# A change to a kernel

A Trainium2 kernel in raw Bass. Each change is traced through the code before it is run; then its result is given, and at the end why.

## The inputs

From the reference program:

~~~python
kernel_name = 'mk_perceiver_d1_seqx_r8_4dff60'
~~~

The reference program's inputs, by name, type and shape:

~~~text
x: float32 [64, 64, 128]
ctx_1024: float32 [64, 128, 128]
L0_xattn_Wq: float32 [128, 128]
L0_xattn_bq: float32 [128]
L0_xattn_Wk: float32 [128, 128]
L0_xattn_bk: float32 [128]
L0_xattn_Wv: float32 [128, 128]
L0_xattn_bv: float32 [128]
L0_xattn_Wo: float32 [128, 128]
L0_xattn_bo: float32 [128]
L0_xattn_gamma: float32 [128]
L0_xattn_beta: float32 [128]
L0_attn_Wq: float32 [128, 128]
L0_attn_bq: float32 [128]
L0_attn_Wk: float32 [128, 128]
L0_attn_bk: float32 [128]
L0_attn_Wv: float32 [128, 128]
L0_attn_bv: float32 [128]
L0_attn_Wo: float32 [128, 128]
L0_attn_bo: float32 [128]
L0_ffn_shared_w1: float32 [512, 128]
L0_ffn_shared_w2: float32 [128, 512]
L0_ffn_experts_w1: float32 [8, 512, 128]
L0_ffn_experts_w2: float32 [8, 128, 512]
L0_ffn_gate_w: float32 [8, 128]
~~~

## The kernel

This version passes the check below. Parts that the changes do not touch are left out, as marked.

~~~python
import numpy as np
import concourse.bass as bass
from concourse import mybir
from contextlib import ExitStack
F32 = mybir.dt.float32
F16 = mybir.dt.float16
BF16 = mybir.dt.bfloat16
U32 = mybir.dt.uint32
I32 = mybir.dt.int32
ALU = mybir.AluOpType
ACT = mybir.ActivationFunctionType
AX = mybir.AxisListType
B, S, SK, D = 64, 64, 128, 128
HEADS = 16
HD = D // HEADS
P = 128
EPS = 1e-5
E, HID = 8, 512
# ... lines 19 to 22 left out
NT = B * S // P
HALVES = 16
PAIRS = 2
CB = 4
UNITS = 8
VW = 2 * HD + 1
NE = E + 1
# ... lines 30 to 32 left out
HL = 2
ROWS_B = 2 * HL * HD
PAIR = HEADS // UNITS
GT = 4
# ... lines 37 to 40 left out
BT = 2
BR = BT * P
U_N = GT * P
BU = CH // 2
T = B * S
REGION = T + BR
ROW = D + 2
BLOCKS = -(-((2 * T + E * (BR - 1)) // BR) // 8) * 8
LB = 8
N0 = BEFORE * CH
N1 = N0 + BLOCKS * BU
NU = N1 + (FG - BEFORE) * CH
NOWHERE = 1 << 20
ROWS = ["xbq", "xbk", "xbv", "xbo", "abq", "abk", "abv", "abo", "gamma", "beta"]
MATS = ["xWq", "xWk", "xWv", "xWo", "aWq", "aWk", "aWv", "aWo"]
MISC = [("xnT", 0, 2, 0), ("lg", 0, 0, 0), ("qk", 0, -2, 1),
        ("v2", 1, -2, 0), ("s", 1, -2, 1),
        ("q", 2, 2, 0), ("oT", 2, -1, 1),
# ... lines 59 to 65 stand in the diff
PARTS = ((0, NT - 16), (NT - 16, NT - 8), (NT - 8, NT))
PART_AT = {HALVES - 5: 0, HALVES - 1: 1}
LAST = len(PARTS) - 1
LOOPED = 10
SENT = {HALVES - 5: (0, 0, 0, 0, 0, 0, 1, 1), HALVES - 4: (1,) * 8, HALVES - 3: (1,) * 8, HALVES - 2: (1,) * 8,
        HALVES - 1: (1, 1, 1, 1, 1, 1, 0, 0), HALVES: (2, 2, 2, 1, 0, 0, 3, 0), HALVES + 1: (0, 0, 3, 3, 0, 0, 0, 0)}
# ... lines 72 to 75 left out
WSCALE = 256.0
SLOT_OF = {n: s for n, s, _, _ in MISC}
def valid(h):
    return not isinstance(h, int) or 0 <= h < HALVES
def runs(name, h):
    return valid(h) and (name not in ONCE or isinstance(h, int) and h in PART_AT)
def need(eng, sem, value):
    if not isinstance(value, int) or value > 0:
        eng.wait_ge(sem, value)
def perceiver(nc, x, ctx, mats, rows, sw1, sw2, ew1, ew2, gate_w, out):
    es = ExitStack()
    with es:
        def sb(name, shape, dt=F32):
            return es.enter_context(nc.sbuf_tensor(name, shape, dt))
        def sem(name):
            return es.enter_context(nc.semaphore(name))
        attention = ExitStack()
# ... lines 93 to 100 stand in the diff
        causal = sb("causal", [P, P])
        minus_half = sb("minus_half", [P, 2])
        eps2 = sb("eps2", [P, 2])
        scratch = sb("scratch", [P, 8])
# ... lines 105 to 109 left out
        gate_hi = sb("gate_hi", [P, E], F16)
        gate_lo = sb("gate_lo", [P, E], F16)
        iota8 = sb("iota8", [P, E])
        before = sb("before", [P, P], F16)
        ones16 = sb("ones16", [P, P], F16)
        region = sb("region", [P, E])
        block_no = sb("block_no", [1, BLOCKS + 1])
        block_no_i = sb("block_no_i", [1, BLOCKS + 1], I32)
        fills = sb("fills", [1, T // BR])
        fills_i = sb("fills_i", [1, T // BR], I32)
        upto = sb("upto", [1, E, E])
        padding = sb("padding", [P, BT, ROW])
        wait_mark = sb("wait_mark", [P, 1])
        exp_mark = sb("exp_mark", [P, 1])
        w_in = sb("w_in", [P, 4, CH, P])
        W1_hi = sb("W1_hi", [P, NE * HID], F16)
        W1_lo = sb("W1_lo", [P, NE * HID], F16)
        W2_hi = sb("W2_hi", [P, NE * HID], F16)
        W2_lo = sb("W2_lo", [P, NE * HID], F16)
        lg = sb("lg", [P, NT, E])
# ... lines 130 to 132 left out
        gates = sb("gates", [P, NT, 2])
        second_exp = sb("second_exp", [P, NT])
        chosen = [sb(f"chosen{n}", [P, NT, E], F16) for n in range(2)]
        either = sb("either", [P, NT, E], F16)
# ... lines 137 to 158 left out
        x2n = sb("x2n", [P, 2, D])
# ... lines 160 to 194 left out
        P2 = asb("P2", [P, 2, P])
        P2T = asb("P2T", [P, 2 * P])
        attention.close()
# ... lines 198 to 206 stand in the diff
        results = nc.dram_tensor("results", (2 * T, D), F32).ap()
        q_rows = nc.dram_tensor("q_rows", (2, P, HL, CB * S), F16).ap()
        k_rows = nc.dram_tensor("k_rows", (2, HL, P, HL, CB * SK), F16).ap()
        bank = [es.enter_context(nc.psum_tensor(f"bank{n}", [P, 512], F32)) for n in range(8)]
        T_ps = bank[0:2]
        M_ps = bank[2:4]
        PV_ps = bank[4:6]
        X_ps = bank[6:8]
        XB = {n: X_ps[b] for n, _, _, b in MISC}
        W_ps = bank[2:6]
        G_ps = X_ps[0]
# ... lines 218 to 220 left out
        x_mats_in, a_mats_in = sem("x_mats_in"), sem("a_mats_in")
        rows_in, x_in, ctx_loaded = sem("rows_in"), sem("x_in"), sem("ctx_loaded")
        w_loaded = [sem(f"w_loaded{r}") for r in range(4)]
        gate_loaded, gate_split = sem("gate_loaded"), sem("gate_split")
        consts_pool = sem("consts_pool")
        setup_pe, setup_ev, setup_dve = sem("setup_pe"), sem("setup_ev"), sem("setup_dve")
        mm = {n: sem(f"mm_{n}") for n in SLOT_OF}
        ev = {n: sem(f"ev_{n}") for n in SLOT_OF}
        m_done, max_done = sem("m_done"), sem("max_done")
        t_done, exp_done = sem("t_done"), sem("exp_done")
        v_done, norm_done, norm_step = sem("v_done"), sem("norm_done"), sem("norm_step")
        p_hi_done, p_lo_dve, p_lo_pool = sem("p_hi_done"), sem("p_lo_dve"), sem("p_lo_pool")
        q_hi_ready, k_hi_ready, v_hi_ready = sem("q_hi_ready"), sem("k_hi_ready"), sem("v_hi_ready")
        q_written, k_written, stacked = sem("q_written"), sem("k_written"), sem("stacked")
        zeroed = sem("zeroed")
        LN = ["x", "y", "x1", "x2"]
        stat = {n: sem(f"stat_{n}") for n in LN}
        vpe_done = {n: sem(f"vpe_{n}") for n in LN}
        rstd_done = {n: sem(f"rstd_{n}") for n in LN}
        normed = {n: sem(f"normed_{n}") for n in LN}
# ... lines 241 to 247 stand in the diff
        d_done, y_done = sem("d_done"), sem("y_done")
        picked, placed, padded = sem("picked"), sem("placed"), sem("padded")
        table, tables_ready = sem("table"), sem("tables_ready")
# ... lines 251 to 257 stand in the diff
        stored = sem("stored")
        block = es.enter_context(nc.Block())
        x_v = x.rearrange("(t two) s d -> (two s) t d", two=2)
        out_v = out.rearrange("(t two) s d -> (two s) t d", two=2)
        ctx_v = ctx.rearrange("b k d -> k b d")
        def two_tiles(h):
            return slice(2 * h, 2 * h + 2) if isinstance(h, int) else bass.ds(h * 2, 2)
        def one_tile(h, t):
            return slice(2 * h + t, 2 * h + t + 1) if isinstance(h, int) else bass.ds(h * 2 + t, 1)
        def half_cols(h):
            return slice(2 * P * h, 2 * P * (h + 1)) if isinstance(h, int) else bass.ds(h * (2 * P), 2 * P)
# ... lines 269 to 280 left out
        def weights_at(h, s):
            n = h * UNITS + s - WEIGHTS_FROM if isinstance(h, int) else -1
            slots = (HALVES + 2) * UNITS - WEIGHTS_FROM
            twice = 2 * NE - slots
            if not 0 <= n < slots:
                return range(0)
            n2 = n - (slots - twice)
            return range(n, n + 1) if n2 < 0 else range(slots - twice + 2 * n2, slots - twice + 2 * n2 + 2)
# ... lines 289 to 298 left out
        def bank_free(eng, name, h):
            at = [n for n, *_ in MISC].index(name)
            own = MISC[at][3]
            for back in list(range(at - 1, -1, -1)) + list(range(len(MISC) - 1, at, -1)):
                n, _, rel, b = MISC[back]
# ... lines 304 to 310 left out
        def _(sp):
# ... lines 312 to 314 left out
            def load_x(h):
                tiles = two_tiles(h)
# ... lines 317 to 325 left out
            def stack(h, r):
                sp.wait_ge(q_written, 16 * h + 16)
                sp.wait_ge(k_written, 32 * h + 32)
                need(sp, t_done, UNITS * (h - 1))
                if not isinstance(h, int) or h < 2:
                    sp.wait_ge(zeroed, 2)
                q_from = q_rows[r].rearrange("(h i) l (b q) -> b (i l) h q", i=HD, b=CB)
                k_from = k_rows[r].rearrange("a (h i) l (b k) -> a b (i l) h k", i=HD, b=CB)
                for b in range(CB):
                    for a in range(HL):
                        rows_ = slice(ROWS_B * b + HL * HD * a, ROWS_B * b + HL * HD * a + HL * HD)
                        sp.dma_start(Qs[r][rows_, :, b, :], q_from[b]).then_inc(stacked, 16)
                        sp.dma_start(Ks[r][rows_, :, :], k_from[a, b]).then_inc(stacked, 16)
            def load_ctx(h, r):
                batches = slice(CB * h, CB * h + CB) if isinstance(h, int) else bass.ds(h * CB, CB)
                need(sp, mm["ctxT"], h - 1)
# ... lines 342 to 353 stand in the diff
            load_ctx(0, 0)
            sp.wait_ge(rows_in, 16 * len(ROWS))
            load_mats(4, a_mats_in)
# ... lines 357 to 369 stand in the diff
            sp.wait_ge(tables_ready, 3)
            for e in range(E):
                first = sp.value_load(pad0[0:1, e:e + 1], min_val=0, max_val=E * REGION - BR)
                sp.dma_start(listed[bass.ds(first, BR), :].rearrange("(a p) d -> p a d", p=P),
                             padding[:, :, :]).then_inc(padded, 16)
            sp.wait_ge(padded, 16 * (E + 1))
            sp.wait_ge(listed_done, 16 * 2 * NT)
# ... lines 377 to 387 stand in the diff
            res = results.rearrange("(n t p) d -> p n t d", p=P, n=2)
            for g in range(FG):
                for n in range(2):
                    sp.dma_start(yt[g][:, n, :, :], res[:, n, g * GT:g * GT + GT, :]).then_inc(yt_loaded[g], 16)
            for g in range(FG):
                tiles = slice(g * GT, g * GT + GT)
                sp.wait_ge(routed_added, g + 1)
                if g >= BEFORE:
                    sp.wait_ge(y_done, BEFORE + BLOCKS + g - BEFORE + 1)
                sp.dma_start(out_v[:, tiles, :], x_all[:, tiles, :]).then_inc(stored, 16)
            sp.wait_ge(stored, 16 * FG)
        @block.gpsimd
        def _(pool):
            pool.dma_start(gate_in[:, :], gate_w).then_inc(gate_loaded, 16)
            pool.memset(ident[:, :], 0.0).then_inc(consts_pool, 1)
            pool.memset(causal[:, :], 0.0).then_inc(consts_pool, 1)
            pool.wait_ge(consts_pool, 2)
            pool.affine_select(out=ident[:, :], in_=ident[:, :], compare_op=ALU.not_equal, fill=1.0, base=0,
                               pattern=[[-1, P]], channel_multiplier=1).then_inc(consts_pool, 1)
            pool.affine_select(out=causal[:, :], in_=causal[:, :], compare_op=ALU.is_ge, fill=MASKED, base=0,
                               pattern=[[-1, P]], channel_multiplier=1).then_inc(consts_pool, 1)
            pool.wait_ge(consts_pool, 4)
            pool.memset(causal[S:P, 0:S], MASKED).then_inc(consts_pool, 1)
            pool.wait_ge(consts_pool, 5)
            pool.memset(minus_half[:, :], -0.5).then_inc(consts_pool, 1)
            pool.memset(eps2[:, :], EPS).then_inc(consts_pool, 1)
            def root(n, h):
                i = LN.index(n)
                pool.wait_ge(stat[n], h * 4 + 4)
                need(pool, normed[n], h * 2)
                pool.tensor_tensor(vpe[:, i, :], mv[:, i, :, 1], eps2[:, :], ALU.add).then_inc(vpe_done[n], 1)
                pool.wait_ge(vpe_done[n], h + 1)
                pool.tensor_tensor(rstd[:, i, :], vpe[:, i, :], minus_half[:, :], ALU.pow).then_inc(rstd_done[n], 1)
            def send(part, m):
# ... lines 422 to 428 stand in the diff
                                        in_=rows_of[:, t, n, :], in_offset=None).then_inc(listed_done, 16)
            sends = iter([(part, m) for part, (t0, t1) in enumerate(PARTS) for m in range(2 * (t1 - t0))])
            def send_next():
                send(*next(sends))
            def step(h, r):
                for s in range(UNITS):
# ... lines 435 to 441 left out
                    if s == 4 and valid(h - 1):
                        root("y", h - 1)
                        pool.wait_ge(normed["y"], (h - 1) * 2 + 2)
# ... lines 445 to 458 left out
                    if s == 7 and valid(h):
                        pool.wait_ge(x_in, (h + 1) * 16)
                        need(pool, x1_done, h)
                        pool.tensor_tensor(xb[:, :, :], x_all[:, two_tiles(h), :],
                                           bcast[:, 3:4, :].broadcast_to([P, 2, D]), ALU.add).then_inc(xb_done, 1)
            def setup():
                for r in range(2):
                    pool.memset(V_hi[r][:, :, :, 2 * HD:VW], 1.0).then_inc(consts_pool, 1)
                    pool.memset(V_lo[r][:, :, :, 2 * HD:VW], 0.0).then_inc(consts_pool, 1)
                for e in range(E):
                    pool.memset(iota8[:, e:e + 1], float(e)).then_inc(consts_pool, 1)
                    pool.memset(region[:, e:e + 1], float(e * REGION)).then_inc(consts_pool, 1)
                    pool.memset(upto[:, e, 0:e + 1], 1.0).then_inc(consts_pool, 1)
                    if e < E - 1:
                        pool.memset(upto[:, e, e + 1:E], 0.0).then_inc(consts_pool, 1)
                pool.memset(ones16[:, :], 1.0).then_inc(consts_pool, 1)
                pool.memset(padding[:, :, :], 0.0).then_inc(consts_pool, 1)
                pool.memset(before[:, :], 1.0).then_inc(consts_pool, 1)
                pool.iota(block_no_i[:, :], pattern=[[1, BLOCKS + 1]], base=0, channel_multiplier=0).then_inc(consts_pool, 1)
                pool.iota(fills_i[:, :], pattern=[[BR, T // BR]], base=0, channel_multiplier=0).then_inc(consts_pool, 1)
                for n in range(2):
                    pool.iota(rows_of[:, :, n, D:D + 1].bitcast(I32), pattern=[[P, NT], [0, 1]], base=n * T,
                              channel_multiplier=1).then_inc(consts_pool, 1)
                pool.wait_ge(consts_pool, CONSTS - 4)
                pool.affine_select(out=before[:, :], in_=before[:, :], compare_op=ALU.is_gt, fill=0.0, base=0,
                                   pattern=[[1, P]], channel_multiplier=-1).then_inc(consts_pool, 1)
                pool.memset(padding[:, :, D:D + 1].bitcast(I32), NOWHERE).then_inc(consts_pool, 1)
                pool.tensor_copy(block_no[:, :], block_no_i[:, :]).then_inc(consts_pool, 1)
                pool.tensor_copy(fills[:, :], fills_i[:, :]).then_inc(consts_pool, 1)
                pool.wait_ge(setup_dve, 2)
            pool.wait_ge(consts_pool, 7)
            most_steps(pool, step, setup)
            step(HALVES + 2, 0)
            for _ in range(2 * NT - sum(map(sum, SENT.values()))):
                send_next()
            def scatter(i):
                for b in range(LB):
                    pool.wait_ge(y_done, i * LB + BEFORE + b + 1)
                    need(pool, block_seen, i * LB + b)
# ... lines 498 to 504 stand in the diff
            with pool.Fori(1, BLOCKS // LB) as i:
                scatter(i)
            for g in range(0, FG, 2):
# ... lines 508 to 511 left out
        def _(act):
            for n, v in enumerate(rows):
                act.dma_start(row_in[n:n + 1, :], v.rearrange("(a n) -> a n", a=1)).then_inc(rows_in, 16)
            act.wait_ge(consts_pool, 7)
            act.activation(exp_mark[:, :], eps2[:, 0:1], ACT.Exp)
            act.wait_ge(setup_pe, 1)
            act.activation(WT[:, 0:4, :], T_ps[0][:, :], ACT.Copy).then_inc(setup_ev, 1)
            act.wait_ge(setup_pe, 2)
            act.activation(vec[:, :], T_ps[1][:, 0:len(ROWS) + E], ACT.Copy).then_inc(setup_ev, 1)
# ... lines 521 to 533 left out
            def second_weight(part):
                tiles = slice(*PARTS[part])
# ... lines 536 to 540 left out
            def step(h, r):
                f, a, b, c, d = h + 2, h + 1, h - 1, h - 2, h - 3
                for s in range(UNITS):
# ... lines 544 to 566 left out
                    if s == 2 and valid(f):
                        act.wait_ge(mm["q"], f + 1)
# ... lines 569 to 577 left out
                    if s == 3 and valid(c):
                        act.wait_ge(nbias_done, c + 1)
                        need(act, mm["pT"], c)
                        for t in range(2):
                            act.activation(P2[:, t, :], sm[:, t, :], ACT.Exp, bias=nbias[:, t:t + 1], scale=ASCALE,
# ... lines 583 to 592 stand in the diff
                        act.activation(k_parts[:, 0, :], XB["k"][:, :], ACT.Identity, bias=col("xbk")).then_inc(k_hi_ready, 1)
                    if s == 4 and valid(c):
                        need(act, mm["z"], c)
                        evacuate("pT", c, P2T[:, :], XB["pT"][:, 0:2 * P])
                    if s == 5 and valid(a):
                        act.wait_ge(mm["v"], a + 1)
# ... lines 599 to 607 stand in the diff
                    if beside(h) is not None and s == 2:
                        second_weight(beside(h))
                    for n in weights_at(h, s):
                        weights_hi(n)
            def unit(n, k):
                act.wait_ge(u_done, n + 1)
                need(act, hlo_done, n - RING + 1)
                act.activation(h32[k % RING][:, :], U_ps[k % RING][:, :], ACT.Silu, scale=1.0 / WSCALE).then_inc(silu_done, 1)
# ... lines 616 to 631 stand in the diff
                unit(n, n)
# ... lines 633 to 640 stand in the diff
                routed(i, False)
            routed(BLOCKS // LB - 1, True)
# ... lines 643 to 645 left out
        def _(dve):
            for r in range(2):
                dve.memset(Qs[r][:, :, :, :], 0.0).then_inc(zeroed, 1)
            dve.wait_ge(consts_pool, 4)
            dve.tensor_scalar(neg_ident[:, :], ident[:, :], -1.0, None, ALU.mult).then_inc(setup_dve, 1)
            def setup():
                dve.wait_ge(consts_pool, CONSTS)
                dve.wait_ge(setup_ev, 2)
                dve.tensor_scalar(gate_hi[:, :], gateT, WSCALE, None, ALU.mult).then_inc(gate_split, 1)
# ... lines 655 to 683 left out
            def route(part, stage):
                t0, t1 = PARTS[part]
                nt = t1 - t0
                tiles = slice(t0, t1)
                base = GATE_STEPS * part
# ... lines 689 to 696 left out
                if stage == 1:
                    dve.wait_ge(top_done, logs + nt)
                    dve.tensor_tensor(gates[:, tiles, 0], top[:, tiles, 1], top[:, tiles, 0], ALU.subtract).then_inc(gate_step, 1)
# ... lines 700 to 702 left out
                    dve.tensor_copy(idxf[:, tiles, :], idx[:, tiles, 0:2]).then_inc(gate_step, 1)
                if stage == 2:
                    dve.wait_ge(gate_exp, part + 1)
                    dve.tensor_scalar(gates[:, tiles, 1], second_exp[:, tiles], 1.0, None, ALU.add).then_inc(gate_step, 1)
                    dve.wait_ge(gate_step, base + 3)
                    dve.reciprocal(gates[:, tiles, 0], gates[:, tiles, 1]).then_inc(gate_step, 1)
                    dve.wait_ge(gate_step, base + 4)
                    dve.tensor_tensor(gates[:, tiles, 1], gates[:, tiles, 0], second_exp[:, tiles], ALU.mult).then_inc(gate_step, 1)
                if stage == 3:
                    dve.wait_ge(gate_step, base + 5)
                    for n in range(2):
                        dve.tensor_scalar(rows_of[:, tiles, n, D + 1:D + 2], gates[:, tiles, n:n + 1], 1.0 / WSCALE, None,
                                          ALU.mult).then_inc(gate_step, 1)
                        dve.tensor_tensor(chosen[n][:, tiles, :], iota8[:, :].unsqueeze(1).broadcast_to([P, nt, E]),
                                          idxf[:, tiles, n].unsqueeze(2).broadcast_to([P, nt, E]),
                                          ALU.is_equal).then_inc(gate_step, 1)
                    dve.wait_ge(gate_step, base + 9)
                    dve.tensor_tensor(either[:, tiles, :], chosen[0][:, tiles, :], chosen[1][:, tiles, :],
# ... lines 721 to 725 left out
                if stage == 5:
                    dve.wait_ge(mm["rank"], part + 1)
                    dve.tensor_tensor(row_at[:, tiles, :], R_ps[:, t0 * E:t1 * E].rearrange("p (t e) -> p t e", e=E),
                                      region[:, :].unsqueeze(1).broadcast_to([P, nt, E]), ALU.add).then_inc(ev["rank"], 1)
                    if part == LAST:
                        dve.tensor_copy(load[:, :], R_ps[0:1, NT * E:NT * E + E]).then_inc(table, 1)
                    dve.wait_ge(ev["rank"], part + 1)
# ... lines 733 to 752 left out
            def step(h, r):
                f, a, b, c, d = h + 2, h + 1, h - 1, h - 2, h - 3
                for s in range(UNITS):
# ... lines 756 to 758 left out
                    if valid(hm):
                        dve.wait_ge(m_done, u + 1)
                        need(dve, t_done, u + 1 - 2 * UNITS)
                        slot = (r * UNITS + s + 2) % (2 * UNITS)
# ... lines 763 to 767 left out
                    if s == 1 and valid(c):
                        dve.wait_ge(mm["s"], c + 1)
                        need(dve, p2_done, 2 * c)
                        dve.tensor_tensor(sm[:, :, :], XB["s"][:, 0:2 * P].rearrange("p (t k) -> p t k", k=P),
                                          causal[:, :].unsqueeze(1).broadcast_to([P, 2, P]), ALU.add).then_inc(ev["s"], 1)
# ... lines 773 to 775 left out
                    if s == 1 and valid(c):
                        dve.wait_ge(ev["s"], c + 1)
                        dve.tensor_reduce(smax[:, :], sm[:, :, :], AX.X, ALU.max).then_inc(sm_max, 1)
                        dve.wait_ge(sm_max, c + 1)
                        dve.tensor_scalar(nbias[:, :], smax[:, :], -ASCALE, None, ALU.mult).then_inc(nbias_done, 1)
                    if s == 0 and valid(h + 3):
                        dve.wait_ge(x_in, (h + 4) * 16)
# ... lines 783 to 789 stand in the diff
                        dve.scalar_tensor_tensor(q_parts[:, 1, :], XB["q"][:, 0:2 * P], vec[:, 0:1],
                                                 q_parts[:, 0, :], ALU.add, ALU.subtract).then_inc(ev["q"], 1)
                    if s == 3 and valid(b):
                        dve.wait_ge(mm["y"], b + 1)
                        need(dve, normed["y"], 2 * b)
                        dve.tensor_tensor(yb[:, :, :], XB["y"][:, 0:2 * P].rearrange("p (t k) -> p t k", k=P),
                                          bcast[:, 0:1, :].broadcast_to([P, 2, D]), ALU.add).then_inc(ev["y"], 1)
                        dve.wait_ge(ev["y"], b + 1)
# ... lines 798 to 801 left out
                    if s == 4 and valid(f):
                        dve.wait_ge(k_hi_ready, f + 1)
                        dve.scalar_tensor_tensor(k_parts[:, 1, :], XB["k"][:, :], vec[:, 1:2],
                                                 k_parts[:, 0, :], ALU.add, ALU.subtract).then_inc(ev["k"], 1)
# ... lines 806 to 809 left out
                    if s == 5 and valid(a):
                        dve.wait_ge(v_hi_ready, a + 1)
                        dve.tensor_tensor(V_lo[1 - r][:, :, :, 0:2 * HD].rearrange("p t h w -> p (t h) w"),
                                          XB["v"][:, :].rearrange("p (n w) -> p n w", w=2 * HD),
                                          V_hi[1 - r][:, :, :, 0:2 * HD].rearrange("p t h w -> p (t h) w"),
                                          ALU.subtract).then_inc(ev["v"], 1)
                    if s == 5 and valid(b):
                        dve.wait_ge(x1_done, b + 1)
                        statistics("x1", b, x1[1 - r])
# ... lines 819 to 828 stand in the diff
                        dve.wait_ge(x1b_done, c + 1)
                        for t in range(2):
                            last = dve.scalar_tensor_tensor(x_all[:, one_tile(c, t), :].rearrange("p t d -> p (t d)"),
                                                            XB["z"][:, t * P:t * P + P],
                                                            rrs[:, t:t + 1], x1b[r][:, t, :], ALU.mult, ALU.add)
# ... lines 834 to 839 left out
                        statistics("x2", c, x_all[:, two_tiles(c), :])
                    if beside(h) is not None and s < 6:
                        route(beside(h), s)
                    for n in weights_at(h, s):
                        weights_lo(n)
            def unit(n, k):
                dve.wait_ge(hhi_done, n + 1)
# ... lines 847 to 862 stand in the diff
                tiles = x_all[:, g * GT:g * GT + GT, :]
                dve.scalar_tensor_tensor(tiles, Y_ps[g % 2][:, :].rearrange("p (t d) -> p t d", d=D), 1.0 / WSCALE, tiles,
                                         ALU.mult, ALU.add).then_inc(y_done, 1)
            def routed_in(g):
# ... lines 867 to 873 left out
                dve.wait_ge(y_done, g + 1 + (BLOCKS if g >= BEFORE else 0))
                tiles = x_all[:, g * GT:g * GT + GT, :]
                dve.tensor_tensor(tiles, tiles, buf[:, 0, :, :], ALU.add).then_inc(routed_added, 1)
# ... lines 877 to 884 stand in the diff
                                shared_out(BEFORE - 1)
                            else:
# ... lines 887 to 894 stand in the diff
            most_steps(dve, step, setup)
            shared_before(0, EARLY * CH)
            step(HALVES + 2, 0)
            for stage in range(6):
                route(LAST, stage)
            dve.wait_ge(table, 1)
            dve.tensor_tensor(fill[:, :, :], load[:, :].unsqueeze(2).broadcast_to([1, E, T // BR]),
                              fills[:, :].unsqueeze(1).broadcast_to([1, E, T // BR]), ALU.is_gt).then_inc(table, 1)
            dve.tensor_tensor(pad0[:, :], load[:, :], region[0:1, :], ALU.add).then_inc(tables_ready, 1)
            dve.wait_ge(table, 2)
            dve.tensor_reduce(nblocks[:, :], fill[:, :, :], AX.X, ALU.add).then_inc(table, 1)
            dve.wait_ge(table, 3)
            dve.tensor_tensor(blocks_upto[:, :, :], nblocks[:, :].unsqueeze(1).broadcast_to([1, E, E]), upto[:, :, :],
                              ALU.mult).then_inc(table, 1)
            dve.wait_ge(table, 4)
# ... lines 910 to 946 left out
        def _(pe):
# ... lines 948 to 981 left out
            def shared_bank(name, h, ring):
# ... lines 983 to 1022 left out
                if name == "s":
                    pe.wait_ge(ev["qk"], h + 1)
# ... lines 1025 to 1027 left out
                if name == "pT":
                    pe.wait_ge(p2_done, 2 * h + 2)
                    for t in range(2):
                        last = pe.transpose(x[:, t * P:t * P + P], P2[:, t, :], ident[:, :])
                if name == "z":
                    pe.wait_ge(ev["pT"], h + 1)
# ... lines 1034 to 1048 stand in the diff
                t0, t1 = PARTS[part]
                pe.wait_ge(picked, 2 * part + 2)
                pe.matmul(R_ps[:, t0 * E:t1 * E], before[:, :], either[:, t0:t1, :].rearrange("p t e -> p (t e)"),
                          start=True, stop=False)
                for t in range(t0, t1 - 1):
# ... lines 1054 to 1073 left out
            def step(h, r):
                for s in range(UNITS):
# ... lines 1076 to 1102 left out
                    for back in VALUES_AT[s]:
# ... lines 1104 to 1108 left out
                        if sv == 0:
                            pe.wait_ge(ev["v"], hv + 1)
# ... lines 1111 to 1118 left out
                        last.then_inc(v_done, 1)
                    for name, slot, rel, _ in MISC:
                        if slot == s and runs(name, h + rel):
# ... lines 1122 to 1128 stand in the diff
                            else:
                                shared_bank(name, h + rel, 1 - r if rel % 2 else r)
                    for n in weights_at(h, s):
                        weights(n)
            def up(n, k, w, xx, width):
                need(pe, silu_done, n - RING + 1)
                for c in range(U_N // width):
                    for m, (ww, part) in enumerate(((W1_hi, 0), (W1_hi, 1), (W1_lo, 0))):
                        last = pe.matmul(U_ps[k % RING][:, c * width:c * width + width], ww[:, w(c)], xx[part],
                                         start=(m == 0), stop=(m == 2))
                last.then_inc(u_done, 1)
            def down(n, k, w, y, width, first, end):
                pe.wait_ge(hhi_done, n + 1)
                pe.wait_ge(hlo_done, n + 1)
                chunks, tiles = U_N // width, width // P
                for c in range(chunks):
                    for t in range(tiles):
                        cols = slice(c * width + t * P, c * width + t * P + P)
                        for m, (hh, ww) in enumerate(((h_hi, W2_hi), (h_hi, W2_lo), (h_lo, W2_hi))):
                            last = pe.matmul(y[:, t * D:t * D + D], hh[k % RING][:, cols], ww[:, w(c)],
                                             start=(first and c == 0 and t == 0 and m == 0),
                                             stop=(end and c == chunks - 1 and t == tiles - 1 and m == 2))
                last.then_inc(d_done, 1)
# ... lines 1152 to 1178 stand in the diff
                down(i * (LB * BU) + N0 + b * BU + q, b * BU + q, lambda c: bass.ds(col + (q * BU + c) * P, P),
                     Y_ps[b % 2], BR, q == 0, q == BU - 1)
            def routed(i, end):
                for m in range(LB * BU):
# ... lines 1183 to 1190 stand in the diff
                        routed_up(i, b, q, col[i * LB + b])
                    routed_down(i, m // BU, m % BU, col[i * LB + m // BU])
# ... lines 1193 to 1203 stand in the diff
                        if m == 0:
                            pe.wait_ge(tables_ready, 2)
                        if m % BU == 0:
                            col[m // BU] = weights_of(m // BU)
                        routed_up(0, m // BU, m % BU, col[m // BU])
# ... lines 1209 to 1211 left out
            pe.wait_ge(exp_done, UNITS * HALVES)
            pe.wait_ge(wt_lo, 2 * NE)
            for n in range(AHEAD):
# ... lines 1215 to 1221 stand in the diff
            shared_before(EARLY * CH, N0)
            for i in range(BLOCKS // LB):
                routed(i, i == BLOCKS // LB - 1)
# ... lines 1225 to 1249 left out
~~~

## The check

Each version is built for the chip and then run in the instruction-level simulator with its race detector on. The run must end, and the outputs must be finite and agree with the reference within bounds. A version can fail by a data race, a semaphore race, a deadlock, NaN or inf, wrong values, a read of memory that it has not written, or a refusal by the build. The simulator fills memory that was never written with NaN and refuses most reads of bytes that still belong to an earlier tile.

## Change 1, to the kernel above

~~~diff
--- before.py
+++ after.py
@@ -59,7 +59,6 @@
         ("ctxT", 3, 2, 0), ("y", 3, -1, 1),
         ("k", 4, 2, 0), ("rank", 4, 0, 0), ("pT", 4, -2, 1),
         ("v", 5, 1, 1), ("z", 5, -2, 0),
-        ("x2T", 6, -3, 1),
         ("x1T", 7, -1, 1)]
 ONCE = ("lg", "rank")
 GATE_STEPS = 9
@@ -93,8 +92,7 @@
         def asb(name, shape, dt=F32):
             return attention.enter_context(nc.sbuf_tensor(name, shape, dt))
         x_all = sb("x_all", [P, NT, D])
-        x2T_hi = sb("x2T_hi", [P, NT * P], F16)
-        x2T_lo = sb("x2T_lo", [P, NT * P], F16)
+        x2T = sb("x2T", [P, HL, NT * P], F16)
         rows_of = sb("rows_of", [P, NT, 2, ROW])
         ident = sb("ident", [P, P])
         neg_ident = sb("neg_ident", [P, P], BF16)
@@ -198,9 +196,8 @@
         h32 = [sb(f"h32_{r}", [P, U_N]) for r in range(RING)]
         h_hi = [sb(f"h_hi{r}", [P, U_N], F16) for r in range(RING)]
         h_lo = [sb(f"h_lo{r}", [P, U_N], F16) for r in range(RING)]
-        xrow = [sb(f"xrow{r}", [P, BT, ROW]) for r in range(LB)]
-        xT_hi = [sb(f"xT_hi{r}", [P, BR], F16) for r in range(2)]
-        xT_lo = [sb(f"xT_lo{r}", [P, BR], F16) for r in range(2)]
+        row_info = [sb(f"row_info{r}", [P, BT, 2]) for r in range(LB)]
+        xT = [sb(f"xT{r}", [P, HL, BR], F16) for r in range(LB)]
         y_sb = [sb(f"y_sb{r}", [P, BT, D]) for r in range(RING)]
         yt = [sb(f"yt{g}", [P, 2, GT, D]) for g in range(FG)]
         listed = nc.dram_tensor("listed", (E * REGION + BR, ROW), F32).ap()
@@ -241,7 +238,7 @@
         xb_done, yg_done, x1_done, x1b_done = sem("xb_done"), sem("yg_done"), sem("x1_done"), sem("x1b_done")
         x2_done = ev["z"]
         sm_max, nbias_done, p2_done, rrs_done = sem("sm_max"), sem("nbias_done"), sem("p2_done"), sem("rrs_done")
-        x2T_hi_done = sem("x2T_hi_done")
+        x2_hi_done, x2T_in, rows_copied = sem("x2_hi_done"), sem("x2T_in"), sem("rows_copied")
         wt_pe, wt_hi, wt_lo = sem("wt_pe"), sem("wt_hi"), sem("wt_lo")
         top_done, gate_step, gate_exp = sem("top_done"), sem("gate_step"), sem("gate_exp")
         u_done, silu_done, hhi_done, hlo_done = sem("u_done"), sem("silu_done"), sem("hhi_done"), sem("hlo_done")
@@ -251,7 +248,6 @@
         row_step, rows_full, block_seen = sem("row_step"), sem("rows_full"), sem("block_seen")
         listed_done = sem("listed_done")
         loaded = [sem(f"loaded{r}") for r in range(LB)]
-        xT_pe, xT_hi_done, xT_lo_done = sem("xT_pe"), sem("xT_hi_done"), sem("xT_lo_done")
         scattered = [sem(f"scattered{r}") for r in range(RING)]
         yt_loaded = [sem(f"yt_loaded{g}") for g in range(FG)]
         yt_summed, odd_summed, routed_added = sem("yt_summed"), sem("odd_summed"), sem("routed_added")
@@ -342,12 +338,29 @@
                 need(sp, ctx_loaded, 16 * h)
                 sp.dma_start(ctx_in[:, r, :, :],
                              ctx_v[:, batches, :]).then_inc(ctx_loaded, 16)
+            def x2_rows(h):
+                sp.wait_ge(rows_full, h + 1)
+                need(sp, x2T_in, 32 * h)
+                need(sp, rows_copied, 16 * h)
+                for t in range(2 * h, 2 * h + 2):
+                    sp.dma_start_transpose(x2T[:, :, t * P:t * P + P], rows_of[:, t, 0, 0:D].bitcast(F16)).then_inc(x2T_in, 16)
+                sp.dma_start(rows_of[:, 2 * h:2 * h + 2, 1, 0:D],
+                             rows_of[:, 2 * h:2 * h + 2, 0, 0:D]).then_inc(rows_copied, 16)
+            def load_weight(n):
+                e = n // 2
+                w = ((ew1, ew2)[n % 2][e] if e < E else (sw1, sw2)[n % 2])
+                need(sp, wt_pe, n - 3)
+                sp.dma_start(w_in[:, n % 4, :, :],
+                             w.rearrange("(c p) d -> p c d", p=P) if n % 2 == 0 else w.rearrange("d (c h) -> d c h", h=P)
+                             ).then_inc(w_loaded[n % 4], 16)
             def turn(h, r):
                 if valid(h + 2):
                     load_x(h + 2)
                 if valid(h + 1):
                     load_ctx(h + 1, 1 - r)
                 write_parts(h, r)
+                if valid(h - 5):
+                    x2_rows(h - 5)
                 stack(h, r)
             load_x(0)
             load_mats(0, x_mats_in)
@@ -357,13 +370,15 @@
             load_x(1)
             for h in range(HALVES):
                 turn(h, h % 2)
-            for n in range(2 * NE):
-                e = n // 2
-                w = ((ew1, ew2)[n % 2][e] if e < E else (sw1, sw2)[n % 2])
-                need(sp, wt_pe, n - 3)
-                sp.dma_start(w_in[:, n % 4, :, :],
-                             w.rearrange("(c p) d -> p c d", p=P) if n % 2 == 0 else w.rearrange("d (c h) -> d c h", h=P)
-                             ).then_inc(w_loaded[n % 4], 16)
+            for n in range(4):
+                load_weight(n)
+            for h in range(HALVES - 2, HALVES + 3):
+                for slot in range(UNITS):
+                    if slot == 3:
+                        x2_rows(h - 3)
+                    for n in weights_at(h, slot):
+                        if n + 4 < 2 * NE:
+                            load_weight(n + 4)
             sp.wait_ge(consts_pool, CONSTS)
             sp.dma_start(listed[E * REGION:E * REGION + BR, :].rearrange("(a p) d -> p a d", p=P),
                          padding[:, :, :]).then_inc(padded, 16)
@@ -377,11 +392,13 @@
             def fetch(i):
                 for b in range(LB):
                     need(sp, scattered[b % RING], i * (32 * LB // RING) + 32 * (b // RING - 1))
+                    if i > 0:
+                        sp.wait_ge(u_done, i * (LB * BU) + N0 + (b + 1 - LB) * BU)
                     first = sp.value_load(row0[0:1, one(i * LB + b)], min_val=0, max_val=E * REGION)
-                    sp.dma_start(xrow[b][:, :, :], listed[bass.ds(first, BR), :].rearrange("(a p) d -> p a d", p=P)
+                    sp.dma_start_transpose(xT[b][:, :, :], listed[bass.ds(first, BR), 0:D].bitcast(F16)).then_inc(loaded[b], 16)
+                    sp.dma_start(row_info[b][:, :, :], listed[bass.ds(first, BR), D:ROW].rearrange("(a p) d -> p a d", p=P)
                                  ).then_inc(loaded[b], 16)
-            fetch(0)
-            with sp.Fori(1, BLOCKS // LB) as i:
+            for i in range(BLOCKS // LB):
                 fetch(i)
             for r in range(RING):
                 sp.wait_ge(scattered[r], 32 * (BLOCKS // RING))
@@ -422,7 +439,7 @@
                 t0, t1 = PARTS[part]
                 n, t = m // (t1 - t0), t0 + m % (t1 - t0)
                 if m == 0:
-                    pool.wait_ge(rows_full, t1 // 2)
+                    pool.wait_ge(rows_copied, 16 * (t1 // 2))
                 if t == t0:
                     pool.wait_ge(placed, 2 * part + 1 + n)
                 pool.indirect_dma_start(out=listed[:, :], out_offset=bass.IndirectOffsetOnAxis(ap=row_no[:, n, t:t + 1], axis=0),
@@ -498,7 +515,7 @@
                     pool.tensor_tensor(wait_mark[:, :], eps2[:, 0:1], eps2[:, 0:1], ALU.add).then_inc(block_seen, 1)
                     for t in range(BT):
                         pool.indirect_dma_start(out=results[:, :],
-                                                out_offset=bass.IndirectOffsetOnAxis(ap=xrow[b][:, t, D:D + 1].bitcast(U32), axis=0),
+                                                out_offset=bass.IndirectOffsetOnAxis(ap=row_info[b][:, t, 0:1].bitcast(U32), axis=0),
                                                 in_=y_sb[b % RING][:, t, :], in_offset=None,
                                                 bounds_check=2 * T - 1, oob_is_err=False).then_inc(scattered[b % RING], 16)
             scatter(0)
@@ -583,10 +600,7 @@
                                            accum_out=rs[:, t:t + 1]).then_inc(p2_done, 1)
                     if s == 3 and valid(d):
                         act.wait_ge(normed["x2"], 2 * d + 2)
-                        for t in range(2):
-                            last = act.activation(rows_of[:, one_tile(d, t), :, 0:D].rearrange("p t n d -> p (t n) d"),
-                                                  x2n[:, t:t + 1, :].broadcast_to([P, 2, D]), ACT.Copy)
-                        last.then_inc(rows_full, 1)
+                        act.activation(rows_of[:, two_tiles(d), 0, 0:D // 2].bitcast(F16), x2n[:, :, :], ACT.Copy).then_inc(x2_hi_done, 1)
                     if s == 4 and valid(f):
                         act.wait_ge(mm["k"], f + 1)
                         need(act, k_written, 32 * f)
@@ -599,9 +613,6 @@
                         need(act, v_done, UNITS * (a - 1))
                         act.activation(V_hi[1 - r][:, :, :, 0:2 * HD].rearrange("p t h w -> p (t h) w"),
                                        XB["v"][:, :].rearrange("p (n w) -> p n w", w=2 * HD), ACT.Copy).then_inc(v_hi_ready, 1)
-                    if s == 6 and valid(d):
-                        act.wait_ge(mm["x2T"], d + 1)
-                        act.activation(x2T_hi[:, half_cols(d)], XB["x2T"][:, 0:2 * P], ACT.Copy).then_inc(x2T_hi_done, 1)
                     if s == 7 and valid(b):
                         need(act, mm["v2"], b)
                         evacuate("x1T", b, x1T_sb[:, :], XB["x1T"][:, 0:2 * P])
@@ -616,16 +627,9 @@
                 act.wait_ge(silu_done, n + 1)
                 need(act, d_done, n - RING + 1)
                 act.activation(h_hi[k % RING][:, :], h32[k % RING][:, :], ACT.Copy).then_inc(hhi_done, 1)
-            def block_in(j, b):
-                act.wait_ge(xT_pe, j + 1)
-                if not isinstance(j, int) or j > 1:
-                    act.wait_ge(u_done, j * BU + (N0 - 2 * BU + BU))
-                act.activation(xT_hi[b % 2][:, :], X_ps[b % 2][:, 0:BR], ACT.Copy).then_inc(xT_hi_done, 1)
             def routed(i, end):
                 for b in range(LB):
                     for q in range(BU):
-                        if q == 0 and not (end and b == LB - 1):
-                            block_in(i * LB + b + 1, b + 1)
                         unit(i * (LB * BU) + N0 + b * BU + q, b * BU + q)
             most_steps(act, step, setup)
             for n in range(EARLY * CH):
@@ -633,8 +637,6 @@
             step(HALVES + 2, 0)
             second_weight(LAST)
             for n in range(EARLY * CH, N0):
-                if n == N0 - BU:
-                    block_in(0, 0)
                 unit(n, n)
             routed(0, False)
             with act.Fori(1, BLOCKS // LB - 1) as i:
@@ -783,7 +785,6 @@
                         statistics("x", h + 3, x_all[:, two_tiles(h + 3), :])
                     if s == 2 and valid(d):
                         need(dve, rows_full, d)
-                        need(dve, mm["x2T"], d)
                         normalise("x2", d, x_all[:, two_tiles(d), :], x2n)
                     if s == 2 and valid(f):
                         dve.wait_ge(q_hi_ready, f + 1)
@@ -819,10 +820,11 @@
                     if s == 6 and valid(b):
                         need(dve, mm["x1T"], b)
                         normalise("x1", b, x1[1 - r], x1n)
-                    if s == 6 and valid(d):
-                        dve.wait_ge(x2T_hi_done, d + 1)
-                        dve.tensor_tensor(x2T_lo[:, half_cols(d)], XB["x2T"][:, 0:2 * P],
-                                          x2T_hi[:, half_cols(d)], ALU.subtract).then_inc(ev["x2T"], 1)
+                    if s == 3 and valid(d):
+                        dve.wait_ge(x2_hi_done, d + 1)
+                        dve.tensor_tensor(rows_of[:, two_tiles(d), 0, D // 2:D].bitcast(F16), x2n[:, :, :],
+                                          rows_of[:, two_tiles(d), 0, 0:D // 2].bitcast(F16),
+                                          ALU.subtract).then_inc(rows_full, 1)
                     if s == 6 and valid(c):
                         dve.wait_ge(mm["z"], c + 1)
                         dve.wait_ge(rrs_done, c + 1)
@@ -847,16 +849,12 @@
                 need(dve, d_done, n - RING + 1)
                 dve.tensor_tensor(h_lo[k % RING][:, :], h32[k % RING][:, :], h_hi[k % RING][:, :],
                                   ALU.subtract).then_inc(hlo_done, 1)
-            def block_in(j, b):
-                dve.wait_ge(xT_hi_done, j + 1)
-                dve.tensor_tensor(xT_lo[b % 2][:, :], X_ps[b % 2][:, 0:BR], xT_hi[b % 2][:, :],
-                                  ALU.subtract).then_inc(xT_lo_done, 1)
             def block_out(i, b):
                 dve.wait_ge(d_done, i * (LB * BU) + N0 + b * BU + BU)
                 need(dve, scattered[b % RING], i * (32 * LB // RING) + 32 * (b // RING))
                 for t in range(BT):
                     last = dve.tensor_scalar(y_sb[b % RING][:, t, :], Y_ps[b % 2][:, t * D:t * D + D],
-                                             xrow[b][:, t, D + 1:D + 2], None, ALU.mult)
+                                             row_info[b][:, t, 1:2], None, ALU.mult)
                 last.then_inc(y_done, 1)
             def shared_out(g):
                 dve.wait_ge(d_done, (g + 1) * CH if g < BEFORE else N1 + (g - BEFORE + 1) * CH)
@@ -877,8 +875,6 @@
             def routed(i, first, end):
                 for b in range(LB):
                     for q in range(BU):
-                        if q == 0 and not (end and b == LB - 1):
-                            block_in(i * LB + b + 1, b + 1)
                         unit(i * (LB * BU) + N0 + b * BU + q, b * BU + q)
                         if q == BU - 1:
                             if first and b == 0:
@@ -887,8 +883,6 @@
                                 block_out(i if b else i - 1, (b - 1) % LB)
             def shared_before(first, end):
                 for n in range(first, end):
-                    if n == N0 - BU:
-                        block_in(0, 0)
                     unit(n, n)
                     if n % CH == 1 and n > 1:
                         shared_out(n // CH - 1)
@@ -1034,15 +1028,11 @@
                     pe.wait_ge(ev["v2"], h + 1)
                     for t in range(2):
                         last = pe.matmul(x[:, t * D:t * D + D], P2T[:, t * P:t * P + P], V2[:, t, :], start=True, stop=True)
-                if name == "x2T":
-                    pe.wait_ge(normed["x2"], 2 * h + 2)
-                    for t in range(2):
-                        last = pe.transpose(x[:, t * P:t * P + P], x2n[:, t, :], ident[:, :])
                 last.then_inc(mm[name], 1)
             def logits(part):
                 for t in range(*PARTS[part]):
-                    for n, (xx, g) in enumerate(((x2T_hi, gate_hi), (x2T_hi, gate_lo), (x2T_lo, gate_hi))):
-                        last = pe.matmul(G_ps[:, t * E:t * E + E], xx[:, t * P:t * P + P], g[:, :],
+                    for n, (xx, g) in enumerate(((0, gate_hi), (0, gate_lo), (1, gate_hi))):
+                        last = pe.matmul(G_ps[:, t * E:t * E + E], x2T[:, xx, t * P:t * P + P], g[:, :],
                                          start=(n == 0), stop=(n == 2))
                 last.then_inc(mm["lg"], 1)
             def ranks(part):
@@ -1122,7 +1112,7 @@
                             bank_free(pe, name, h)
                             if name == "lg":
                                 pe.wait_ge(gate_split, 2)
-                                pe.wait_ge(ev["x2T"], PARTS[PART_AT[h]][1] // 2)
+                                pe.wait_ge(x2T_in, 16 * PARTS[PART_AT[h]][1])
                                 logits(PART_AT[h])
                             elif name == "rank":
                                 ranks(PART_AT[h])
@@ -1152,27 +1142,19 @@
             def shared_up(n):
                 g, c = (n // CH) if n < N0 else BEFORE + (n - N1) // CH, n % CH
                 tokens = slice(g * GT * P, (g + 1) * GT * P)
-                up(n, n, lambda _: slice(E * HID + c * P, E * HID + c * P + P), (x2T_hi[:, tokens], x2T_lo[:, tokens]), U_N)
+                up(n, n, lambda _: slice(E * HID + c * P, E * HID + c * P + P), (x2T[:, 0, tokens], x2T[:, 1, tokens]), U_N)
             def shared_down(n):
                 g, c = (n // CH) if n < N0 else BEFORE + (n - N1) // CH, n % CH
                 if c == 0:
                     need(pe, y_done, g - 1 + (BLOCKS if n >= N1 else 0))
                 down(n, n, lambda _: slice(E * HID + c * P, E * HID + c * P + P), Y_ps[g % 2], U_N, c == 0, c == CH - 1)
-            def block_rows(j, b, i):
-                need(pe, xT_lo_done, j - 1)
-                pe.wait_ge(loaded[b % LB], (i + b // LB) * 16 + 16)
-                for t in range(BT):
-                    last = pe.transpose(X_ps[b % 2][:, t * P:t * P + P], xrow[b % LB][:, t, 0:D], ident[:, :])
-                last.then_inc(xT_pe, 1)
             def weights_of(j):
                 return pe.value_load(w_col[0:1, one(j)], min_val=0, max_val=E * HID)
             def routed_up(i, b, q, col):
-                j = i * LB + b
                 if q == 0:
-                    pe.wait_ge(xT_hi_done, j + 1)
-                    pe.wait_ge(xT_lo_done, j + 1)
+                    pe.wait_ge(loaded[b % LB], (i + b // LB) * 32 + 32)
                 up(i * (LB * BU) + N0 + b * BU + q, b * BU + q, lambda c: bass.ds(col + (q * BU + c) * P, P),
-                   (xT_hi[b % 2][:, :], xT_lo[b % 2][:, :]), BR)
+                   (xT[b % LB][:, 0, :], xT[b % LB][:, 1, :]), BR)
             def routed_down(i, b, q, col):
                 if q == 0:
                     pe.wait_ge(y_done, i * LB + BEFORE + b - 1)
@@ -1183,8 +1165,6 @@
                     b, q = (m + AHEAD) // BU, (m + AHEAD) % BU
                     if q == 0 and not (end and b >= LB):
                         col[i * LB + b] = weights_of(i * LB + b)
-                    if q == 0 and not (end and b + 1 >= LB):
-                        block_rows(i * LB + b + 1, b + 1, i)
                     if end and b >= LB:
                         shared_up(N1 + m + AHEAD - LB * BU)
                     else:
@@ -1193,11 +1173,6 @@
             def shared_before(first, end):
                 for n in range(first, end):
                     m = n + AHEAD - N0
-                    if m == -BU:
-                        pe.wait_ge(table, 1)
-                        pe.wait_ge(ev["rank"], LAST + 1)
-                    if m >= -BU and m % BU == 0:
-                        block_rows(m // BU + 1, m // BU + 1, 0)
                     if m < 0:
                         shared_up(n + AHEAD)
                     else:
@@ -1215,7 +1190,8 @@
                 shared_up(n)
             shared_before(0, EARLY * CH)
             step(HALVES + 2, 0)
-            for name in ("x2T", "x1T", "z"):
+            pe.wait_ge(x2T_in, 32 * HALVES)
+            for name in ("x1T", "z"):
                 pe.wait_ge(ev[name], HALVES)
             logits(LAST)
             ranks(LAST)
~~~

### Trace

1. The hunks in order.
 - MISC loses `x2T` (slot 6, rel -3, bank 1).
 - `x2T_hi`/`x2T_lo` become `x2T [P, 2, NT*P]` F16.
 - `xrow`, `xT_hi`, `xT_lo` become `row_info[8]` and `xT[8]`.
 - Semaphores `x2_hi_done`, `x2T_in`, `rows_copied` are new. `x2T_hi_done`, `xT_pe`, `xT_hi_done`, `xT_lo_done` go.
 - SP gains `x2_rows` (two transposes and a copy) and `load_weight`, with a new interleave after the turns.
 - `fetch` is unrolled, transposes `listed` into `xT[b]`, and waits on `u_done`.
 - Pool waits on `rows_copied` and takes scatter indices from `row_info`.
 - ACT writes only the hi half in `rows_of`; DVE writes the lo half and increments `rows_full`.
 - ACT and DVE lose `block_in`; PE loses `block_rows` and the x2T transpose. PE reads `x2T` and `xT[b]`.

2. Constants: T=4096, NT=32, BR=256, CH=4 from the 512/128 layout, BU=2. `BLOCKS` = ceil(10232/256) = 40, which is five groups of eight.

3. Does the packed row hold what the transpose reads? ROW is 130 fp32. ACT writes `0:D // 2` viewed as F16, 128 hi values per tile. DVE writes `D // 2:D`, 128 lo values. The view `rows_of[:, t, 0, 0:D].bitcast(F16)` is therefore [128, 256]: hi, then lo. Its transpose is 256 rows, folded as 2 x 128, matching `x2T[:, :, t*P:t*P+P]`. PE then takes index 0 as hi and 1 as lo. The layout closes.

4. Is the transpose legal? The element is 2 bytes, the issuer is SP, the destination is SBUF, and partition counts 128 and 256 are multiples of 16. The Trainium skill's DMA page also lists 32-byte SBUF alignment. Destination steps are 256 B for `x2T` and whole 1024 B tiles for `xT`. The source tile offset is t*1040 B, which is 16 modulo 32 for odd t. Whether the rule binds a source is not stated, so some doubt stays. All transposes come from SP, so the two-stream corruption does not arise.

5. Handoff of `rows_of`. ACT waits `normed["x2"]` at 2d+2, writes hi and increments `x2_hi_done`. DVE waits d+1 there, subtracts and increments `rows_full`. May `x2n` be overwritten too early? `normalise("x2", d)` is preceded by `need(dve, rows_full, d)`. The DVE subtraction comes after the ACT read, so both readers are finished. The removed wait on `mm["x2T"]` belonged to a PE read that is gone.

6. Does the second copy have its data? SP waits `rows_full` at h+1, transposes tiles 2h and 2h+1, and copies slot 0 to slot 1. Columns D and D+1 are outside the copy, so the iota and gate writes are disjoint. For part 0 Pool waits `rows_copied` >= 16*8 = 128, halves 0 to 7. For part 1 it waits 192, and for the last 256. Each further copy needs `rows_copied` at 16h, so a lower count cannot be met by mixed increments. The padding's columns `0:D`, which the transpose reads as F16, remain all zero.

7. Does `x2T_in` admit partial completions? The two transposes of a half share it, but the next half waits for 32h. PE waits 16*16 = 256 for part 0 and 16*24 = 384 for part 1, both multiples of 32, and 512 before the last logits. The threshold needs all engines' increments, as the Trainium skill's DMA page requires.

8. Can PE wait for ever at part 0? Logits run at step 11 slot 0 and need `x2_rows(7)`, in SP turn 12. Before it stand `load_ctx(13)`, needing `mm["ctxT"]` 12 (half 11, PE step 9), and `write_parts(12)`, whose q and k parts come at step 10 slots 2 and 4. `stack(11)` in turn 11 needs `t_done` 80, and half 11 is already wanted by the scores at step 10 slot 6. `rows_full` 8 comes from DVE step 10 slot 3. Everything lies before step 11. The bodies of `load_x` and `write_parts` are left out.

9. A general turn: `x2_rows(h-5)` needs step h-2 slot 3, while the scores of half h need `stack(h)` around step h-1 slot 6. No cycle.

10. Part 1 needs `x2_rows(11)` before step 15 slot 0. SP has finished turn 15 by about step 14 slot 6; loads 0 to 3 need no `wt_pe`. Could a weight wait sit in front? `weights_at` needs 9 <= slots <= 18 to place all 18 weights with at most two per slot, so WEIGHTS_FROM lies in 126 to 135 and the first weight is at step 15 slot 6 or later. At loop h=14 nothing precedes `x2_rows(11)`, which waits DVE step 14 slot 3. Closed.

11. Later turns: h=16, slot 3 needs DVE step 16 slot 3. DVE weights through slot 2 need indices loaded four earlier. `load_weight(n + 4)` waits `wt_pe` n+1, exactly the PE read of buffer n%4. All 18 loads are issued. At h=18 `x2_rows(15)` needs `rows_full` 16, produced in the final step; PE waits for 512 only after its own final step.

12. Early shared units read `x2T` before that 512 wait. Part 1 gives tiles 0 to 23, groups 0 to 5. EARLY and AHEAD are left out, so their last group cannot be computed here.

13. `fetch`, i=0: the first touch follows `padded` and `listed_done`, so attention memory under the new tiles is done with. i=1, b=0: SP waits `u_done` N0+16-14 = N0+2, precisely the two up units of block 0. i=4, b=7: N0+64 is the last up of block 31. The `xT` reuse is ordered.

14. `row_info` reuse: readers are DVE `block_out` and Pool's indirect DMA. The kept `scattered` wait reaches block j-2*RING; RING is unseen. It covers block j-8 if RING is at most 4, and the same value guarded the eight `xrow` slots, read at the same two places and in PE's `block_rows`. The wait lags PE by several blocks, with no cycle against AHEAD, whose PE consumer now waits later than `block_rows` did.

15. `loaded[b]` gets two DMAs, 32 per group. PE waits `(i + b // LB) * 32 + 32`: block 8 seen from i=0 waits slot 0 at 64. DVE is ordered through `d_done`, and Pool through `y_done`. The next pair on the semaphore is behind `u_done`.

16. Removed PSUM use: `x1T` now follows `pT` in bank 1, and the wrap from `qk` meets `x1T`. The body of `bank_free` is partly left out, but its walk is over MISC. X_ps is no longer written in the routed phase, so the dropped `table` and `ev["rank"]` waits have no write to guard; `weights_of` still follows `tables_ready` 2. `x2T` has the old size, and the tail buffers shrink by about 2 KiB; `h32`, `h_hi` and `h_lo` keep their place.

17. Weighing: no certain fault appears. Doubts are the source alignment in step 4, the F16 view with a looped tile index, and the hidden EARLY. The riskiest new access is the PE read of `x2T`, closed by `pe.wait_ge(x2T_in, 16 * PARTS[PART_AT[h]][1])`; the transpose into `xT[b]` is closed by the `u_done` wait. The forecast is a pass.

Verdict before the run: it passes the check (chance of passing: 71 in 100).

### Result

The version passed the check. It also gave the right result on a Trainium2 chip.

## Why change 1 passed

A near version failed with a semaphore race:

~~~text
SemaphoreRace: Pool (I-1641) waits for semaphore $188 rows_copied >= 128, which can be met by SP (I-453) (incremented it to 128) and also by SP (I-486) (incremented it to 144): on hardware the wait may pass after either.
~~~

From that version to this one (the hunks that bear on the fault; 11 others are left out):

~~~diff
--- before.py
+++ after.py
@@ -342,8 +341,10 @@
             def x2_rows(h):
                 sp.wait_ge(rows_full, h + 1)
+                need(sp, x2T_in, 32 * h)
+                need(sp, rows_copied, 16 * h)
                 for t in range(2 * h, 2 * h + 2):
-                    sp.dma_start_transpose(x2T[:, :, t * P:t * P + P], rows_of[:, t, 0, 0:XR]).then_inc(x2T_in, 16)
-                sp.dma_start(rows_of[:, 2 * h:2 * h + 2, 1, 0:XR],
-                             rows_of[:, 2 * h:2 * h + 2, 0, 0:XR]).then_inc(rows_copied, 16)
+                    sp.dma_start_transpose(x2T[:, :, t * P:t * P + P], rows_of[:, t, 0, 0:D].bitcast(F16)).then_inc(x2T_in, 16)
+                sp.dma_start(rows_of[:, 2 * h:2 * h + 2, 1, 0:D],
+                             rows_of[:, 2 * h:2 * h + 2, 0, 0:D]).then_inc(rows_copied, 16)
             def load_weight(n):
                 e = n // 2
~~~

The easiest place to break was the shared completion count in `x2_rows`. Pool's part 0 send waits `rows_copied` for `16 * (t1 // 2)`, which is 16 * 8 = 128. The line that keeps this sound is `need(sp, rows_copied, 16 * h)`: the copy of half 8 is issued only after the count has reached 128, so no increment of a later copy can stand in for one of an earlier copy.

The near version lacked that line and `need(sp, x2T_in, 32 * h)`. Its message says Pool's wait for `rows_copied >= 128` could be met by the SP increment to 128 and also by the one to 144. 144 is 16 * 9, likely the copy of half 8. The Trainium skill's DMA page gives the same rule: with two DMAs in flight on one semaphore, the later one's engine completions can fill the count before the earlier data has landed.

The same reasoning covers `x2T_in`, where PE waits `16 * PARTS[PART_AT[h]][1]`, 256 and 384, both multiples of 32. The printed hunk also changes how the rows are addressed, `0:XR` against `0:D` with `bitcast(F16)`, and 11 further hunks are not printed; the message speaks only of the count on `rows_copied`. That the two `need` lines alone cure it was not run.

The trace in hindsight. The forecast was right. Steps 6 and 7 decided it: they recount 128, 192 and 256 for `rows_copied`, and 256, 384 and 512 for `x2T_in`, and name the per-half waits that keep partial counts out.

One statement in step 16 is false: `x1T` does not follow `pT` in bank 1. The MISC entry `("v", 5, 1, 1)` puts `v` in bank 1 between them, so with `x2T` gone `x1T` follows `v`. The wrap from `qk` to `x1T` is as the step says, and the forecast did not turn on the slip.

The pass settles for this kernel the doubts of steps 4 and 17 about source alignment at odd tiles and the F16 view with a looped tile index, on the chip as well. It also settles step 12's unseen `EARLY`, at least as far as the checker orders it.

Step 8 rested on the left-out bodies of `load_x` and `write_parts`, steps 12 and 14 on the unseen `EARLY`, `AHEAD` and `RING`, and step 16 on the partly hidden `bank_free`.

To carry over. When DMAs of successive loop trips share one semaphore and another engine waits for an intermediate total, check that each DMA beyond that total is issued only after the full count of the DMAs within it, or after the wait itself.
